# Expert-block pipeline of the Mamba + MoE kernel: exchange of PSUM banks m0 and m1, looser tensor-engine waits, and a new order of block work on the tensor and sync queues

A Trainium2 kernel in raw Bass, reviewed for correctness before it was run.

## The reference

~~~python
import numpy as np
import jax
import jax.numpy as jnp
def _softmax(x, axis=-1):
    return jax.nn.softmax(x, axis=axis)
def _gelu(x):
    return jax.nn.gelu(x, approximate=True)
def _silu(x):
    return jax.nn.silu(x)
def _sigmoid(x):
    return jax.nn.sigmoid(x)
def _layernorm(x, axis=-1, eps=1e-05):
    m = jnp.mean(x, axis=axis, keepdims=True)
    v = jnp.var(x, axis=axis, keepdims=True)
    return (x - m) / jnp.sqrt(v + eps)
def _scatter_add(tgt, idx, src, axis=0):
    return tgt.at[idx].add(src)
def _segment_sum(src, seg, n):
    return jax.ops.segment_sum(src, seg, n)
kernel_name = 'mk_prb_d1_jaxref_r4_14a4fa'
def setup_inputs(seed: int=0):
    np.random.seed(seed)
    _w = jnp.asarray
    def _L0_attn_setup():
        import math
        import jax, jax.numpy as jnp
        import numpy as np
        D_MODEL = 256
        D_STATE = 16
        D_CONV = 4
        EXPAND = 2
        D_INNER = D_MODEL * EXPAND
        B_SZ = 2
        L_SEQ = 512
        DT_MIN = 0.001
        DT_MAX = 0.1
        def _silu(v):
            return v * jax.nn.sigmoid(v)
        def _mamba(x, in_proj_w, conv_w, conv_b, x_proj_w, dt_proj_w, dt_proj_b, A_log, D, out_proj_w):
            xz = jnp.einsum('bld,ed->ble', x, in_proj_w)
            x_in, z = jnp.split(xz, 2, axis=-1)
            xc = jnp.swapaxes(x_in, 1, 2)
            xc = jax.lax.conv_general_dilated(xc, conv_w, window_strides=(1,), padding=[(D_CONV - 1, 0)], dimension_numbers=('NCH', 'OIH', 'NCH'), feature_group_count=D_INNER)
            xc = xc + conv_b[None, :, None]
            x_in = _silu(jnp.swapaxes(xc, 1, 2))
            dbc = jnp.einsum('bld,ed->ble', x_in, x_proj_w)
            delta_in = dbc[..., :D_INNER]
            Bp = dbc[..., D_INNER:D_INNER + D_STATE]
            Cp = dbc[..., D_INNER + D_STATE:]
            delta = jax.nn.softplus(jnp.einsum('bld,ed->ble', delta_in, dt_proj_w) + dt_proj_b)
            A = -jnp.exp(A_log)
            def step(h, inp):
                dt, bt, ct, xt = inp
                dA = jnp.exp(dt[:, :, None] * A[None])
                h = dA * h + dt[:, :, None] * bt[:, None, :] * xt[:, :, None]
                y = jnp.einsum('bds,bs->bd', h, ct) + D * xt
                return (h, y)
            tm = lambda a: jnp.swapaxes(a, 0, 1)
            h0 = jnp.zeros((x.shape[0], D_INNER, D_STATE), x.dtype)
            _, y = jax.lax.scan(step, h0, (tm(delta), tm(Bp), tm(Cp), tm(x_in)))
            y = jnp.swapaxes(y, 0, 1)
            return jnp.einsum('ble,de->bld', y * _silu(z), out_proj_w)
        key = jax.random.key(seed)
        ks = jax.random.split(key, 8)
        def lin(k, out_f, in_f):
            return jax.random.normal(k, (out_f, in_f), jnp.float32) / np.sqrt(in_f)
        x = jax.random.normal(ks[0], (B_SZ, L_SEQ, D_MODEL), jnp.float32)
        in_proj_w = lin(ks[1], 2 * D_INNER, D_MODEL)
        conv_w = jax.random.normal(ks[2], (D_INNER, 1, D_CONV), jnp.float32) / np.sqrt(D_CONV)
        conv_b = jnp.zeros((D_INNER,), jnp.float32)
        x_proj_w = lin(ks[3], 2 * D_STATE + D_INNER, D_INNER)
        dt_proj_w = lin(ks[4], D_INNER, D_INNER)
        dt = jnp.exp(jax.random.uniform(ks[5], (D_INNER,), jnp.float32) * (math.log(DT_MAX) - math.log(DT_MIN)) + math.log(DT_MIN))
        dt_proj_b = dt + jnp.log(-jnp.expm1(-dt))
        A_log = jnp.log(jnp.tile(jnp.arange(1, D_STATE + 1, dtype=jnp.float32), (D_INNER, 1)))
        D = jnp.ones((D_INNER,), jnp.float32)
        out_proj_w = lin(ks[6], D_MODEL, D_INNER)
        return dict(x=x, in_proj_w=in_proj_w, conv_w=conv_w, conv_b=conv_b, x_proj_w=x_proj_w, dt_proj_w=dt_proj_w, dt_proj_b=dt_proj_b, A_log=A_log, D=D, out_proj_w=out_proj_w)
    _L0_attn_in = _L0_attn_setup()
    def _L0_ffn_setup():
        import jax, jax.numpy as jnp
        import numpy as np
        TOP_K = 2
        key = jax.random.key(seed)
        k1, k2, k3, k4 = jax.random.split(key, 4)
        B, N, D, E, F = (4, 512, 256, 8, 1024)
        x = jax.random.normal(k1, (B, N, D), dtype=jnp.float32)
        gate_w = jax.random.normal(k2, (D, E), dtype=jnp.float32) * D ** (-0.5)
        w1 = jax.random.normal(k3, (E, D, F), dtype=jnp.float32) * D ** (-0.5)
        w2 = jax.random.normal(k4, (E, F, D), dtype=jnp.float32) * F ** (-0.5)
        return {'x': x, 'gate_w': gate_w, 'w1': w1, 'w2': w2}
    _L0_ffn_in = _L0_ffn_setup()
    _d = {'L0_attn_x': _L0_attn_in['x'], 'L0_attn_in_proj_w': _L0_attn_in['in_proj_w'], 'L0_attn_conv_w': _L0_attn_in['conv_w'], 'L0_attn_conv_b': _L0_attn_in['conv_b'], 'L0_attn_x_proj_w': _L0_attn_in['x_proj_w'], 'L0_attn_dt_proj_w': _L0_attn_in['dt_proj_w'], 'L0_attn_dt_proj_b': _L0_attn_in['dt_proj_b'], 'L0_attn_A_log': _L0_attn_in['A_log'], 'L0_attn_D': _L0_attn_in['D'], 'L0_attn_out_proj_w': _L0_attn_in['out_proj_w'], 'L0_ffn_gate_w': _L0_ffn_in['gate_w'], 'L0_ffn_w1': _L0_ffn_in['w1'], 'L0_ffn_w2': _L0_ffn_in['w2']}
    _x0 = _d['L0_attn_x']
    _d['L0_attn_x'] = jax.random.normal(jax.random.fold_in(jax.random.key(seed), 1), (1, 4096, 256), dtype=_x0.dtype)
    del _x0
    return _d
def reference(L0_attn_x, L0_attn_in_proj_w, L0_attn_conv_w, L0_attn_conv_b, L0_attn_x_proj_w, L0_attn_dt_proj_w, L0_attn_dt_proj_b, L0_attn_A_log, L0_attn_D, L0_attn_out_proj_w, L0_ffn_gate_w, L0_ffn_w1, L0_ffn_w2):
    def _L0_attn_ref(x, in_proj_w, conv_w, conv_b, x_proj_w, dt_proj_w, dt_proj_b, A_log, D, out_proj_w):
        import math
        import jax, jax.numpy as jnp
        import numpy as np
        D_MODEL = 256
        D_STATE = 16
        D_CONV = 4
        EXPAND = 2
        D_INNER = D_MODEL * EXPAND
        B_SZ = 2
        L_SEQ = 512
        DT_MIN = 0.001
        DT_MAX = 0.1
        def _silu(v):
            return v * jax.nn.sigmoid(v)
        def _mamba(x, in_proj_w, conv_w, conv_b, x_proj_w, dt_proj_w, dt_proj_b, A_log, D, out_proj_w):
            xz = jnp.einsum('bld,ed->ble', x, in_proj_w)
            x_in, z = jnp.split(xz, 2, axis=-1)
            xc = jnp.swapaxes(x_in, 1, 2)
            xc = jax.lax.conv_general_dilated(xc, conv_w, window_strides=(1,), padding=[(D_CONV - 1, 0)], dimension_numbers=('NCH', 'OIH', 'NCH'), feature_group_count=D_INNER)
            xc = xc + conv_b[None, :, None]
            x_in = _silu(jnp.swapaxes(xc, 1, 2))
            dbc = jnp.einsum('bld,ed->ble', x_in, x_proj_w)
            delta_in = dbc[..., :D_INNER]
            Bp = dbc[..., D_INNER:D_INNER + D_STATE]
            Cp = dbc[..., D_INNER + D_STATE:]
            delta = jax.nn.softplus(jnp.einsum('bld,ed->ble', delta_in, dt_proj_w) + dt_proj_b)
            A = -jnp.exp(A_log)
            def step(h, inp):
                dt, bt, ct, xt = inp
                dA = jnp.exp(dt[:, :, None] * A[None])
                h = dA * h + dt[:, :, None] * bt[:, None, :] * xt[:, :, None]
                y = jnp.einsum('bds,bs->bd', h, ct) + D * xt
                return (h, y)
            tm = lambda a: jnp.swapaxes(a, 0, 1)
            h0 = jnp.zeros((x.shape[0], D_INNER, D_STATE), x.dtype)
            _, y = jax.lax.scan(step, h0, (tm(delta), tm(Bp), tm(Cp), tm(x_in)))
            y = jnp.swapaxes(y, 0, 1)
            return jnp.einsum('ble,de->bld', y * _silu(z), out_proj_w)
        return _mamba(x, in_proj_w, conv_w, conv_b, x_proj_w, dt_proj_w, dt_proj_b, A_log, D, out_proj_w)
    def _L0_ffn_ref(x, gate_w, w1, w2):
        import jax, jax.numpy as jnp
        import numpy as np
        TOP_K = 2
        E = gate_w.shape[-1]
        gate_logits = jnp.einsum('bnd,de->bne', x, gate_w)
        gate_probs = jax.nn.softmax(gate_logits, axis=-1)
        top_k_probs, top_k_idx = jax.lax.top_k(gate_probs, TOP_K)
        top_k_weights = top_k_probs / jnp.sum(top_k_probs, axis=-1, keepdims=True)
        comb = jnp.sum(jax.nn.one_hot(top_k_idx, E, dtype=x.dtype) * top_k_weights[..., None], axis=2)
        h = jax.nn.gelu(jnp.einsum('bnd,edf->benf', x, w1))
        expert_out = jnp.einsum('benf,efd->bend', h, w2)
        output = jnp.einsum('bne,bend->bnd', comb, expert_out)
        return output
    x = L0_attn_x
    xn = _layernorm(x, axis=-1)
    x = x + _L0_attn_ref(xn, L0_attn_in_proj_w, L0_attn_conv_w, L0_attn_conv_b, L0_attn_x_proj_w, L0_attn_dt_proj_w, L0_attn_dt_proj_b, L0_attn_A_log, L0_attn_D, L0_attn_out_proj_w) + _L0_ffn_ref(xn, L0_ffn_gate_w, L0_ffn_w1, L0_ffn_w2)
    return x
_drawn_inputs = setup_inputs
def setup_inputs(seed=0):
    import zlib
    import numpy as np
    out = dict(_drawn_inputs(seed))
    spreads = {'L0_attn_conv_b': (0.0, 0.1), 'L0_attn_D': (1.0, 0.2)}
    factors = {}
    for name, (base, spread) in spreads.items():
        noise = np.random.default_rng([zlib.crc32(name.encode()), seed]).standard_normal(out[name].shape)
        drawn = base * np.exp(spread * noise) if base else spread * noise
        out[name] = jnp.asarray(drawn.astype(out[name].dtype))
    for name, factor in factors.items():
        out[name] = (out[name] * factor).astype(out[name].dtype)
    return out
~~~

## The kernel before

This version passed the check below.

Parts that the change does not touch are left out, as marked.

~~~python
from contextlib import ExitStack
import numpy as np
import concourse.bass as bass
from concourse import mybir
ALU = mybir.AluOpType
ACT = mybir.ActivationFunctionType
F32 = mybir.dt.float32
F32R = mybir.dt.float32r
I32 = mybir.dt.int32
AX_X = mybir.AxisListType.X
P = 128
L = 4096
D = 256
KD = D // P
DI = 512
CT = DI // P
S = 16
TAPS = 4
T = 256
NCH = L // T
TT = T // P
NT = L // P
SQ = 4
NQ = S // SQ
STEPS = CT * NQ
E = 8
F = 1024
FT = F // P
HF = F // 2
SLOTS = 72
GROUPS = NCH // 2
GS = 2 * STEPS
GM = SLOTS // (GROUPS - 2)
BLOCK_AT = [m * GS // GM for m in range(GM - 1)] + [GS - 4]
FOLD_FROM = GS - 4
AHEAD = 2
EPS = 1e-5
SP_CUT = 30.0
PJ_X, PJ_OUT, PJ_Z, PJ_DT, PJ_BC, PJ_SPREAD = 8, 10, 11, 13, 15, 16
PJ_HEAD = 15
# ... lines 41 to 58 left out
def mamba_moe_kernel(nc, x, in_wT, conv_w, conv_b, xp_w, bc_wT, dt_wT, dt_b, A_log, D_skip, out_wT,
                     gate_w, w1, w2, out):
    with ExitStack() as ctx:
        def sb(name, shape, dt=F32):
            return ctx.enter_context(nc.sbuf_tensor(name, shape, dt))
        def sem(name):
            return ctx.enter_context(nc.semaphore(name))
        xnT_d = nc.dram_tensor("xnT_d", [NCH, P, KD * T], F32, kind="Internal").ap()
        rows_d = nc.dram_tensor("rows_d", [(SLOTS + 8) * P, D], F32, kind="Internal").ap()
        yrows_d = nc.dram_tensor("yrows_d", [SLOTS * P, D], F32, kind="Internal").ap()
        mix_d = nc.dram_tensor("mix_d", [L, D], F32, kind="Internal").ap()
        w2s = sb("w2s", [P, E * FT * D])
        w1s = sb("w1s", [P, 3, KD, HF])
        w_in = sb("w_in", [P, KD, 2 * DI])
        w_dt = sb("w_dt", [P, CT, DI])
        w_bc = sb("w_bc", [P, CT, P])
        w_out = sb("w_out", [P, CT, D])
        ident = sb("ident", [P, P])
        pick = sb("pick", [P, 2 * S], F32R)
        a_neg = sb("a_neg", [P, CT, S])
# ... lines 79 to 81 left out
        dskip = sb("dskip", [P, CT])
        gw = sb("gw", [P, KD, E])
        bc = sb("bc", [P, 2, S, T])
        xnT = sb("xnT", [P, KD, T])
        xres = sb("xres", [P, TT, D])
        xraw = sb("xraw", [P, CT, TAPS - 1 + T])
# ... lines 88 to 95 left out
        bcr = sb("bcr", [P, T], F32R)
        xs = sb("xs", [P, 3, D])
        xsT = sb("xsT", [P, KD, P])
        hT = sb("hT", [P, FT, P])
        pos = sb("pos", [P, 2, NT], I32)
        wgt = sb("wgt", [P, 2, NT])
        slot_e = sb("slot_e", [P, SLOTS + AHEAD], I32)
        xc = dx
        xnT_all = w2s[:, 0:L * KD].rearrange("p (j k t) -> p j k t", k=KD, t=T)
        xn_all = w2s[:, L * KD:].rearrange("p (n d) -> p n d", d=D)
        xw_tmp = delta.rearrange("p a c t -> p (a c t)").rearrange("p (c j) -> p c j", c=CT)
        dtw_tmp = dx.rearrange("p a c t -> p (a c t)").rearrange("p (c j) -> p c j", c=CT)
        w1s_flat = w1s.rearrange("p r k f -> p (r k f)")
        hT_flat = hT.rearrange("p f n -> p (f n)")
        zeros = w1s_flat[:, 0:8 * D]
        stats = w1s_flat[:, 8 * D:8 * D + 6 * NT].rearrange("p (n k) -> p n k", k=6)
# ... lines 112 to 124 left out
        hs = ctx.enter_context(nc.psum_tensor("hs", [P, 2, SQ * T], F32))
        ysum = ctx.enter_context(nc.psum_tensor("ysum", [P, 512], F32))
        pj = ctx.enter_context(nc.psum_tensor("pj", [P, 512], F32))
        m0 = ctx.enter_context(nc.psum_tensor("m0", [P, 512], F32))
        m1 = ctx.enter_context(nc.psum_tensor("m1", [P, 512], F32))
# ... lines 130 to 154 left out
        ys_out = [sem(f"ys_out{i}") for i in range(3)]
        xsT_full, xsT_ready, h_full, h_act, y_full, y_ready = (
            sem("xsT_full"), sem("xsT_ready"), sem("h_full"), sem("h_act"), sem("y_full"), sem("y_ready"))
        pick_in = [sem(f"pick_in{i}") for i in range(4)]
        mix_in = [sem(f"mix_in{i}") for i in range(4)]
# ... lines 160 to 166 left out
        N_W = 12
        N_CONST = 6
        block = ctx.enter_context(nc.Block())
        @block.sync
        def _(sp):
# ... lines 172 to 179 left out
            for b in range(SLOTS // 8 + 1):
                nc.sync.dma_start(zview[b], zeros).then_inc(zero_stored, 16)
            sp.wait_ge(head_Tstore, 16 * NCH)
            def load_xnT(J):
                nc.sync.dma_start(xnT[:].rearrange("p k t -> p (k t)"),
                                  xnT_d[bass.ds(J, 1), :, :].rearrange("o p n -> (o p) n")).then_inc(xnT_in, 16)
            def expert_of(slot):
                return sp.value_load(slot_e[0:1, bass.ds(slot, 1)], min_val=0, max_val=E - 1)
            def load_w1(e, hf, ring):
                nc.sync.dma_start(w1s[:, ring].rearrange("p k f -> p (k f)"),
                                  w1[bass.ds(2 * e + hf, 1), :, :].rearrange("o p n -> (o p) n")).then_inc(w1_in[ring], 16)
            def load_rows(slot, ring):
                nc.sync.dma_start(xs[:, ring, :], rows_t[bass.ds(slot, 1), :, :].rearrange("o p d -> (o p) d")
                                  ).then_inc(xs_in[ring], 16)
            def load_w2(e):
                nc.sync.dma_start(w2s[:, e * FT * D:(e + 1) * FT * D], w2[e]).then_inc(w2_load, 16)
            def load_mix(n):
                b = n % 4
                sp.wait_ge(mix_out, 16 * (n // TT + 1))
                if n == 0:
                    for r in range(3):
                        sp.wait_ge(w1_in[r], 16 * (2 * SLOTS // 3 + 1))
                    sp.wait_ge(h_full, 2 * SLOTS + 2)
                wait(sp, fin_out[b], 16 * (n // 4))
                nc.sync.dma_start(fin[:, 3 * b, :], mix_t[:, n, :]).then_inc(mix_in[b], 16)
            def store_out(n):
                sp.wait_ge(fin_ready, n + 1)
                nc.sync.dma_start(out_t[:, n, :], fin[:, 3 * (n % 4), :]).then_inc(fin_out[n % 4], 16)
            load_xnT(1)
            sp.wait_ge(gate_done, NT)
            for e in range(E // 2):
                load_w2(e)
            def body(g, first=False, last=False):
                blocks = not (first or last)
                for kk in range(GS):
                    ci, k = kk // STEPS, kk % STEPS
                    J = 2 * g + ci
                    if k == 8 and not last:
                        sp.wait_ge(pj_full, pj_index(J, PJ_Z + 1) + 1)
                        load_xnT(J + 2)
                    if k == 7:
                        if not (first and ci == 0):
                            sp.wait_ge(pj_free, pj_index(J, PJ_OUT) + 1)
                            nc.sync.dma_start(mix_t[:, bass.ds(TT * (J - 1), TT), :], xres[:]).then_inc(mix_out, 16)
                    if k == 10:
                        wait(sp, mix_out, 16 * J)
                        nc.sync.dma_start(xres[:], x_t[:, bass.ds(TT * J, TT), :]).then_inc(xres_in, 16)
                    if blocks:
                        for m in range(GM):
                            block_io(g, kk, m)
                    if last:
                        if kk >= 4:
                            store_out(kk - 4)
                        if kk < NT - TT:
                            load_mix(kk)
            def block_io(g, kk, m):
                slot = GM * (g - 1) + m
                if kk == BLOCK_AT[m] + 1:
                    e, e_next = expert_of(slot + 1), expert_of(slot + 2)
                    sp.wait_ge(h_full, 2 * slot + 3)
                    load_w1(e, 1, (2 * m + 3) % 3)
                    sp.wait_ge(h_full, 2 * slot + 4)
                    load_w1(e_next, 0, (2 * m + 4) % 3)
                    sp.wait_ge(ys_out[(m + 2) % 3], 16 * (4 * (g - 1) + (m + 2) // 3 + 1))
                    load_rows(slot + 2, (m + 2) % 3)
                if kk == BLOCK_AT[m] + 3:
                    sp.wait_ge(y_ready, slot + 2)
                    nc.sync.dma_start(yrows_t[bass.ds(slot, 1), :, :].rearrange("o p d -> (o p) d"),
                                      xs[:, m % 3, :]).then_inc(ys_out[m % 3], 16)
            body(0, first=True)
            sp.wait_ge(route_ready, 1)
            e = expert_of(0)
            load_w1(e, 0, 0)
            load_w1(e, 1, 1)
            load_w1(expert_of(1), 0, 2)
            sp.wait_ge(scattered, 16 * 2 * NT)
            load_rows(0, 0)
            load_rows(1, 1)
            for r in range(3):
                sp.sem_inc(ys_out[r], 16)
            for e in range(E // 2, E):
                load_w2(e)
            with sp.Fori(1, GROUPS - 1) as g:
                body(g)
            body(GROUPS - 1, last=True)
            sp.wait_ge(pj_free, pj_index(NCH, PJ_OUT) + 1)
            nc.sync.dma_start(mix_t[:, TT * (NCH - 1):TT * NCH, :], xres[:]).then_inc(mix_out, 16)
            for n in range(NT - TT, NT):
                load_mix(n)
            for n in range(NT - 4, NT):
                store_out(n)
            for b in range(4):
                sp.wait_ge(fin_out[b], 16 * NT // 4)
            for r in range(AHEAD):
                sp.wait_ge(xs_in[r], 16 * (SLOTS // 3 + 1))
        @block.gpsimd
        def _(pool):
            nc.gpsimd.memset(zeros, 0.0).then_inc(zero_ready, 1)
            nc.gpsimd.memset(ident[:], 0.0)
            nc.gpsimd.memset(half[:, 0, 0:2 * P], 0.0)
            nc.gpsimd.memset(pickf, 0.0).then_inc(const_ready, 1)
            pool.wait_ge(const_ready, 1)
            nc.gpsimd.affine_select(out=ident[:], in_=ident[:], compare_op=ALU.not_equal, fill=1.0, base=0,
                                    pattern=[[-1, P]], channel_multiplier=1)
            nc.gpsimd.affine_select(out=upper, in_=upper, compare_op=ALU.is_ge, fill=1.0, base=0,
                                    pattern=[[-1, P]], channel_multiplier=1)
            nc.gpsimd.memset(ones, 1.0).then_inc(const_ready, 1)
            nc.gpsimd.affine_select(out=pickf, in_=pickf, compare_op=ALU.not_equal, fill=1.0, base=0,
                                    pattern=[[-1, 2 * S]], channel_multiplier=1).then_inc(const_ready, 1)
            pool.wait_ge(const_ready, 3)
            nc.gpsimd.affine_select(out=pickf, in_=pickf, compare_op=ALU.not_equal, fill=1.0, base=-2 * S,
                                    pattern=[[-1, 2 * S]], channel_multiplier=1).then_inc(const_ready, 1)
            nc.gpsimd.iota(em8i, pattern=[[1, E]], base=-E, channel_multiplier=0).then_inc(const_ready, 1)
            nc.gpsimd.iota(sloti, pattern=[[1, SLOTS]], base=0, channel_multiplier=0).then_inc(const_ready, 1)
            def scatter(n, c):
                nc.gpsimd.indirect_dma_start(
                    out=rows_d, out_offset=bass.IndirectOffsetOnAxis(ap=pos[:, c, n:n + 1], axis=0),
                    in_=xn_all[:, n, :], in_offset=None).then_inc(scattered, 16)
            def gather(n):
                b = n % 4
                wait(pool, fin_ready, n - 3)
                for c in range(2):
                    nc.gpsimd.indirect_dma_start(
                        out=fin[:, 3 * b + 1 + c, :], out_offset=None, in_=yrows_d,
                        in_offset=bass.IndirectOffsetOnAxis(ap=pos[:, c, n:n + 1], axis=0)).then_inc(pick_in[b], 16)
            def make_u(g, kk):
                ci, k = kk // STEPS, kk % STEPS
                J, c, q = 2 * g + ci, k // NQ, k % NQ
                K = GS * g + kk
# ... lines 309 to 317 left out
            def halve(g, kk):
                K = GS * g + kk
# ... lines 320 to 324 left out
            def gate(g, ci, c):
                J = 2 * g + ci
# ... lines 327 to 361 left out
        def _(act):
# ... lines 363 to 383 left out
            def copy_wm(jt):
                act.wait_ge(wm_full, jt + 1)
                nc.scalar.activation(w_dt[:, jt, :], (m0, m1)[jt % 2][:], ACT.Copy).then_inc(wm_free, 1)
            def copy_x(J, pair):
                act.wait_ge(pj_full, pj_ahead(J, PJ_X + pair) + 1)
# ... lines 389 to 445 left out
            def body(g, first=False, last=False):
                for kk in range(GS):
                    ci, k = kk // STEPS, kk % STEPS
                    J = 2 * g + ci
                    if not (last and kk == GS - 1):
                        decay(g if kk < GS - 1 else g + 1, (kk + 1) % GS)
                    if first and kk == 2:
                        act.wait_ge(gap_ready, 1)
                        nc.scalar.activation(small[3], small[3], ACT.Exp).then_inc(gap_exp, 1)
                    prep = not (last and ci == 1)
                    if k < 2:
                        spread_copy(J, 2 + k, first and ci == 0)
                    if prep:
                        if k == 2 or k == 3:
                            copy_x(J + 1, k - 2)
# ... lines 461 to 464 left out
                        if k >= 14:
                            spread_copy(J + 1, k - 14)
                    for m in range(GM):
                        if not (first or last) and kk == BLOCK_AT[m] + 1:
                            slot = GM * (g - 1) + m
                            act.wait_ge(y_full, slot + 1)
                            for hf in range(2):
                                act.wait_ge(h_full, 2 * slot + hf + 3)
                                nc.scalar.activation(
                                    hT[:, 4 * hf:4 * hf + 4, :].rearrange("p f n -> p (f n)"),
                                    (m1, m0)[hf][:], ACT.Gelu_apprx_tanh).then_inc(h_act, 1)
                            nc.scalar.preload_act_table_set("natural_log_exp_and_others")
            act.sem_inc(h_act, 2)
            body(0, first=True)
            with act.Fori(1, GROUPS - 1) as g:
# ... lines 480 to 482 left out
        def _(dve):
# ... lines 484 to 509 left out
            with dve.Fori(0, NT // 4) as i:
                for j in range(4):
                    row = xn_all[:, bass.ds(4 * i + j, 1), :].rearrange("p o d -> p (o d)")
                    nc.vector.tensor_scalar(row, row, mv[:, bass.ds(4 * i + j, 1), 0:1].rearrange("p o k -> p (o k)"),
                                            rstd[:, bass.ds(4 * i + j, 1)], ALU.subtract, ALU.mult
                                            ).then_inc(xn_ready, 1)
            def v(i):
                return w1s_flat[:, D * i:D * i + NT * E].rearrange("p (n e) -> p n e", e=E)
            lg = m1[:, 0:NT * E].rearrange("p (n e) -> p n e", e=E)
            shape = [P, NT, E]
            em8_b = em8.unsqueeze(1).broadcast_to(shape)
# ... lines 521 to 539 left out
            def place():
# ... lines 541 to 544 left out
                dve.wait_ge(prefix_ready, 1)
                below = m0[:, 0:256].rearrange("p (n e) -> p n e", e=E)
                total = m0[:, 256:512].rearrange("p (n e) -> p n e", e=E)
                for e in range(E):
                    ins = nc.vector.tensor_tensor_scan(v(6)[:, :, e], ones[:, 0:NT], total[:, :, e], 0.0, ALU.mult, ALU.add)
# ... lines 550 to 609 left out
            def skip_term(g, ci, c):
                J = 2 * g + ci
# ... lines 612 to 633 left out
            nc.vector.tensor_scalar(a_neg[:], a_neg[:], -1.0, None, ALU.mult).then_inc(a_ready, 1)
            copy_delta(0, 0, 0)
            copy_delta(0, 0, 1)
            cut(0, 0)
            split_bc(0)
            finish_delta(0, 0)
            def body(g, first=False, last=False):
                blocks = not (first or last)
                for kk in range(GS):
                    ci, k = kk // STEPS, kk % STEPS
                    J, c, q = 2 * g + ci, k // NQ, k % NQ
                    K = GS * g + kk
                    prep = not (last and ci == 1)
                    dve.wait_ge(exp_done, K + 1)
                    dve.wait_ge(u_done, K + 1)
                    at_zero = first and ci == 0
                    if not at_zero:
                        dve.wait_ge(carry_saved, K - STEPS + 1)
                    for s in range(SQ):
                        h = hs[:, kk % 2, s * T:(s + 1) * T]
                        start = 0.0 if at_zero else carry[:, c, SQ * q + s:SQ * q + s + 1]
                        ins = nc.vector.tensor_tensor_scan(h, h, u[:, kk % 2, s * T:(s + 1) * T], start, ALU.mult, ALU.add)
                    ins.then_inc(scan_done, 1)
                    if (first or last) and kk % 4 == 1 and not (first and kk == 1):
                        skip_term(g, (kk - 5) // STEPS, (kk // 4 - 1) % CT)
                    if not (first or last) and kk % 4 == 3:
                        skip_term(g, (kk - 7) // STEPS, (kk // 4 - 1) % CT)
                    if first and kk == 1:
                        choose()
                    if first and kk == 2:
                        place()
                    if k == 5 and not at_zero:
                        add_x(J - 1)
                    if prep:
                        if k == 4 or k == 5:
                            conv(J + 1, 1 - ci, k - 4)
                        if k == 8 or k == 10:
                            copy_delta(J + 1, 1 - ci, (k - 8) // 2)
                        if k == 10:
                            cut(J + 1, 1 - ci)
                        if k == 11:
                            split_bc(J + 1)
                        if k == 13:
                            finish_delta(J + 1, 1 - ci)
                    for m in range(GM):
                        if blocks and kk == BLOCK_AT[m]:
                            slot = GM * (g - 1) + m
                            dve.wait_ge(xsT_full, slot + 1)
                            dve.wait_ge(h_full, 2 * slot + 2)
                            nc.vector.tensor_copy(xsT[:].rearrange("p k n -> p (k n)"), m0[:, 0:KD * P]
                                                  ).then_inc(xsT_ready, 1)
                    if last and kk >= 3:
                        add_experts(kk - 3)
                    dve.wait_ge(scan_done, K + 1)
                    nc.vector.tensor_copy(carry[:, c, SQ * q:SQ * q + SQ],
                                          hs[:, kk % 2, :].rearrange("p (s t) -> p s t", s=SQ)[:, :, T - 1]
                                          ).then_inc(carry_saved, 1)
                    if c == 0:
                        dve.wait_ge(pj_free, spread_use(J, q, 3) + 1)
                    if blocks or (first and kk - 2 >= FOLD_FROM) or (last and kk < 2):
                        dve.wait_ge(half_done, K - 1 - FOLD_FROM)
                    else:
                        wait(dve, sum_done, K - 1)
                    nc.vector.tensor_tensor(prod[:, kk % 2, :], hs[:, kk % 2, :],
                                            bc[:, 1, SQ * q:SQ * q + SQ, :].rearrange("p s t -> p (s t)"),
                                            ALU.mult).then_inc(mul_done, 1)
                    for m in range(GM):
                        if blocks and kk == BLOCK_AT[m] + 2:
                            slot = GM * (g - 1) + m
                            dve.wait_ge(y_full, slot + 2)
                            nc.vector.tensor_copy(xs[:, m % 3, :], m1[:, 0:D]).then_inc(y_ready, 1)
            dve.sem_inc(y_ready, 1)
            body(0, first=True)
            with dve.Fori(1, GROUPS - 1) as g:
                body(g)
            body(GROUPS - 1, last=True)
            skip_term(GROUPS - 1, 1, CT - 1)
            add_x(NCH - 1)
            for n in range(GS - 3, NT):
                add_experts(n)
        @block.tensor
        def _(pe):
            def head_transpose(J):
                wait(pe, head_Tcopy, J - 3)
                for tt in range(TT):
                    pe.wait_ge(xn_ready, TT * J + tt + 1)
                    for kd in range(KD):
                        ins = nc.tensor.transpose(hs_bank(J)[:, kd * T + tt * P:kd * T + tt * P + P],
                                                  xn_all[:, TT * J + tt, kd * P:kd * P + P], ident[:])
                ins.then_inc(head_T, 1)
            def merge(jt):
                wait(pe, wm_free, jt - 1)
                for it in range(CT):
                    ins = nc.tensor.matmul((m0, m1)[jt % 2][:], xw_tmp[:, it, P * jt:P * jt + P], dtw_tmp[:, it, :],
                                           start=(it == 0), stop=(it == CT - 1))
                ins.then_inc(wm_full, 1)
            def logits(n):
                if n == 0:
                    pe.wait_ge(head_Tcopy, NCH)
                    pe.wait_ge(wm_free, CT)
                for kd in range(KD):
                    ins = nc.tensor.matmul(m1[:, E * n:E * n + E], xnT_all[:, n // TT, kd, P * (n % TT):P * (n % TT) + P],
                                           gw[:, kd, :], start=(kd == 0), stop=(kd == KD - 1))
                ins.then_inc(gate_done, 1)
            def prefixes():
                pe.wait_ge(mask_ready, 1)
                mask = w1s_flat[:, 5 * D:5 * D + NT * E]
                nc.tensor.matmul(m0[:, 0:256], upper, mask, start=True, stop=True)
                nc.tensor.matmul(m0[:, 256:512], ones, mask, start=True, stop=True).then_inc(prefix_ready, 1)
            def in_proj(J, r, m):
                wait(pe, pj_free, pj_ahead(J, r))
                rows = xnT
                if isinstance(J, int) and J == 0:
                    rows = xnT_all[:, 0]
                elif m == 0:
                    pe.wait_ge(xnT_in, 16 * J)
                for j in range(2):
                    for kd in range(KD):
                        ins = nc.tensor.matmul(pj[:, T * j:T * j + T], w_in[:, kd, P * (m + j):P * (m + j + 1)],
                                               rows[:, kd, :], start=(kd == 0), stop=(kd == KD - 1))
                ins.then_inc(pj_full, 1)
            def delta_proj(J, ci, pair):
                wait(pe, pj_free, pj_ahead(J, PJ_DT + pair))
                if pair == 0:
                    pe.wait_ge(xin_ready, CT * (J + 1))
                for j in range(2):
                    e0 = P * (2 * pair + j)
                    for c in range(CT):
                        ins = nc.tensor.matmul(pj[:, T * j:T * j + T], w_dt[:, c, e0:e0 + P], xin[:, ci, c, :],
                                               start=(c == 0), stop=(c == CT - 1))
                ins.then_inc(pj_full, 1)
            def bc_proj(J, ci):
                wait(pe, pj_free, pj_ahead(J, PJ_BC))
                for c in range(CT):
                    ins = nc.tensor.matmul(pj[:, 0:T], w_bc[:, c, :], xin[:, ci, c, :],
                                           start=(c == 0), stop=(c == CT - 1))
                ins.then_inc(pj_full, 1)
            def spread(J, q, i):
                wait(pe, pj_free, spread_use(J, q, i))
                for j in range(2):
                    row = S * (i // 2) + SQ * q + 2 * (i % 2) + j
                    ins = nc.tensor.matmul(pj[:, T * j:T * j + T], pick[:, row:row + 1].broadcast_to([P, P]), bcr[:],
                                           start=True, stop=True)
                ins.then_inc(pj_full, 1)
            def out_proj(J, ci):
                wait(pe, pj_free, pj_index(J + 1, PJ_OUT))
                pe.wait_ge(gated, CT * (J + 1))
                for tt in range(TT):
                    for c in range(CT):
                        ins = nc.tensor.matmul(pj[:, D * tt:D * tt + D], gz[:, ci, c, P * tt:P * tt + P], w_out[:, c, :],
                                               start=(c == 0), stop=(c == CT - 1))
                ins.then_inc(pj_full, 1)
            def sum_states(g, kk, folded):
                K = GS * g + kk
                q = kk % NQ
                if folded:
                    pe.wait_ge(half_done, K - FOLD_FROM + 1)
                else:
                    pe.wait_ge(mul_done, K + 1)
                if q == 0:
                    wait(pe, y_skip, 2 * CT * g + kk // NQ)
                n = 2 if folded else 4
                for j in range(n):
                    src = half[:, kk % 4, T * j:T * j + T] if folded else prod[:, kk % 2, T * j:T * j + T]
                    ins = nc.tensor.matmul(ysum[:, 0:T], ident[:], src,
                                           start=(q == 0 and j == 0), stop=(q == NQ - 1 and j == n - 1))
                ins.then_inc(sum_done, 1)
            def block_T(g, m):
                slot = GM * (g - 1) + m
                pe.wait_ge(xs_in[m % 3], 16 * (4 * (g - 1) + m // 3 + 1))
                pe.wait_ge(h_act, 2 * slot + 2)
                for kd in range(KD):
                    ins = nc.tensor.transpose(m0[:, P * kd:P * kd + P], xs[:, m % 3, P * kd:P * kd + P], ident[:])
                ins.then_inc(xsT_full, 1)
            def block_h(g, m, i):
                slot = GM * (g - 1) + m
                hf = i // 2
                if i == 0:
                    pe.wait_ge(y_ready, slot + 1)
                    pe.wait_ge(xsT_ready, slot + 1)
                hi = 2 * m + hf
                if i % 2 == 0:
                    pe.wait_ge(w1_in[hi % 3], 16 * (8 * (g - 1) + hi // 3 + 1))
                for f in (2 * (i % 2), 2 * (i % 2) + 1):
                    for kd in range(KD):
                        ins = nc.tensor.matmul((m1, m0)[hf][:, P * f:P * f + P], w1s[:, hi % 3, kd, P * f:P * f + P],
                                               xsT[:, kd, :], start=(kd == 0), stop=(kd == KD - 1))
                if i % 2 == 1:
                    ins.then_inc(h_full, 1)
            def block_y(g, m, i, e):
                slot = GM * (g - 1) + m
                if i == 0:
                    pe.wait_ge(h_act, 2 * slot + 4)
                for f in (2 * i, 2 * i + 1):
                    ins = nc.tensor.matmul(m1[:, 0:D], hT[:, f, :], w2s[:, bass.ds(e * (FT * D) + f * D, D)],
                                           start=(f == 0), stop=(f == FT - 1))
                if i == 3:
                    ins.then_inc(y_full, 1)
            def block_quarter(g, kk, i, e):
                for m in range(GM):
                    if kk == BLOCK_AT[m] + 1:
                        block_h(g, m, i)
                    if kk == BLOCK_AT[m] + 2:
                        block_y(g, m, i, e)
            pe.wait_ge(const_ready, N_CONST)
            pe.wait_ge(w_first, 32)
            head_transpose(0)
            pe.wait_ge(head_Tcopy, 1)
            in_proj(0, PJ_X, 0)
            head_transpose(1)
            head_transpose(2)
            in_proj(0, PJ_X + 1, 2)
            head_transpose(3)
            head_transpose(4)
            in_proj(0, PJ_Z, 4)
            pe.wait_ge(w_load, 16 * N_W)
            for jt in range(CT):
                merge(jt)
            in_proj(0, PJ_Z + 1, 6)
            for J in range(5, NCH):
                head_transpose(J)
            delta_proj(0, 0, 0)
            for n in range(4):
                logits(n)
            delta_proj(0, 0, 1)
            for n in range(4, 8):
                logits(n)
            bc_proj(0, 0)
            pe.wait_ge(pick_ready, 1)
            for i in range(8):
                for n in range(8 + 3 * i, 11 + 3 * i):
                    logits(n)
                if i == 0:
                    pe.wait_ge(pj_free, pj_ahead(0, PJ_BC) + 1)
                spread(0, i // 4, i % 4)
            def body(g, first=False, last=False):
                blocks = not (first or last)
                for kk in range(GS):
                    ci, k = kk // STEPS, kk % STEPS
                    J = 2 * g + ci
                    prep = not (last and ci == 1)
                    e = None
                    if blocks:
                        for m in range(GM):
                            if kk == BLOCK_AT[m] + 2:
                                e = pe.value_load(slot_e[0:1, bass.ds(GM * (g - 1) + m, 1)], min_val=0, max_val=E - 1)
                    if first and kk == 2:
                        prefixes()
                    if blocks:
                        for m in range(GM):
                            if kk == BLOCK_AT[m]:
                                block_T(g, m)
                    for i in range(4):
                        if k < 2:
                            spread(J, 2 + k, i)
                        if prep and k >= 14:
                            spread(J + 1, k - 14, i)
                        if blocks:
                            block_quarter(g, kk, i, e)
                    if prep and (k == 2 or k == 3):
                        in_proj(J + 1, PJ_X + k - 2, 2 * (k - 2))
                    if k == 5 and not (first and ci == 0):
                        out_proj(J - 1, 1 - ci)
                    if prep:
                        if k == 6:
                            in_proj(J + 1, PJ_Z, 4)
                        if k == 7:
                            in_proj(J + 1, PJ_Z + 1, 6)
                        if k == 8 or k == 10:
                            delta_proj(J + 1, 1 - ci, (k - 8) // 2)
                        if k == 11:
                            bc_proj(J + 1, 1 - ci)
                    if blocks:
                        if kk < 3:
                            sum_states(g - 1, kk - 3 + GS, True)
                        else:
                            sum_states(g, kk - 3, True)
                    if first:
                        if 1 <= kk <= FOLD_FROM:
                            sum_states(g, kk - 1, False)
                        if kk - 3 >= FOLD_FROM:
                            sum_states(g, kk - 3, True)
                    if last:
                        if kk == 0:
                            sum_states(g - 1, GS - 3, True)
                            sum_states(g - 1, GS - 2, True)
                        if kk == 1:
                            sum_states(g - 1, GS - 1, True)
                        if kk >= 1:
                            sum_states(g, kk - 1, False)
            pe.sem_inc(h_full, 2)
            pe.sem_inc(y_full, 1)
            body(0, first=True)
            pe.wait_ge(w2_load, 16 * E)
            with pe.Fori(1, GROUPS - 1) as g:
                body(g)
            body(GROUPS - 1, last=True)
            sum_states(GROUPS - 1, GS - 1, False)
            out_proj(NCH - 1, 1)
_INS = {
    "x": (L, D), "in_wT": (D, 2 * DI), "conv_w": (DI, 1, TAPS), "conv_b": (DI,), "xp_w": (DI, DI),
    "bc_wT": (DI, 2 * S), "dt_wT": (DI, DI), "dt_b": (DI,), "A_log": (DI, S), "D_skip": (DI,),
    "out_wT": (DI, D), "gate_w": (D, E), "w1": (2 * E, P, KD * HF), "w2": (E, P, FT * D),
}
def kernel(L0_attn_x, L0_attn_in_proj_w, L0_attn_conv_w, L0_attn_conv_b, L0_attn_x_proj_w, L0_attn_dt_proj_w,
           L0_attn_dt_proj_b, L0_attn_A_log, L0_attn_D, L0_attn_out_proj_w, L0_ffn_gate_w, L0_ffn_w1, L0_ffn_w2):
    import concourse.bacc as bacc
    from concourse.bass_utils import run_bass_kernel_spmd
    w1 = np.asarray(L0_ffn_w1).reshape(E, KD, P, 2, HF).transpose(0, 3, 2, 1, 4).reshape(2 * E, P, KD * HF)
    w2 = np.asarray(L0_ffn_w2).reshape(E, FT, P, D).transpose(0, 2, 1, 3).reshape(E, P, FT * D)
    xp = np.asarray(L0_attn_x_proj_w)
    arrays = {
        "x": np.asarray(L0_attn_x).reshape(L, D), "in_wT": np.asarray(L0_attn_in_proj_w).T,
        "conv_w": L0_attn_conv_w, "conv_b": L0_attn_conv_b, "xp_w": xp[:DI], "bc_wT": xp[DI:].T,
        "dt_wT": np.asarray(L0_attn_dt_proj_w).T, "dt_b": L0_attn_dt_proj_b, "A_log": L0_attn_A_log,
        "D_skip": L0_attn_D, "out_wT": np.asarray(L0_attn_out_proj_w).T, "gate_w": L0_ffn_gate_w, "w1": w1, "w2": w2,
    }
    arrays = {k: np.ascontiguousarray(a) for k, a in arrays.items()}
    nc = bacc.Bacc("TRN2", target_bir_lowering=False, num_devices=1)
    aps = [nc.dram_tensor(k, shape, F32, kind="ExternalInput").ap() for k, shape in _INS.items()]
    out = nc.dram_tensor("out", (L, D), F32, kind="ExternalOutput").ap()
    mamba_moe_kernel(nc, *aps, out)
# ... lines 956 to 958 left out
~~~

## The change

The transposed rows of a slot move to bank `m1` and the expert output to `m0`. The transpose of the next slot then needs only the first GELU of the current one, and the first half of `block_h` no longer waits for the previous output to be copied out. On the tensor engine, the projections that feed the scan are issued ahead of the block quarters. On the sync queue, the block work is split into loads and stores, with the loads of a step issued first so that weights and rows arrive early.

~~~diff
--- before.py
+++ after.py
@@ -225,15 +225,17 @@
                         wait(sp, mix_out, 16 * J)
                         nc.sync.dma_start(xres[:], x_t[:, bass.ds(TT * J, TT), :]).then_inc(xres_in, 16)
                     if blocks:
                         for m in range(GM):
-                            block_io(g, kk, m)
+                            block_loads(g, kk, m)
+                        for m in range(GM):
+                            store_block(g, kk, m)
                     if last:
                         if kk >= 4:
                             store_out(kk - 4)
                         if kk < NT - TT:
                             load_mix(kk)
-            def block_io(g, kk, m):
+            def block_loads(g, kk, m):
                 slot = GM * (g - 1) + m
                 if kk == BLOCK_AT[m] + 1:
                     e, e_next = expert_of(slot + 1), expert_of(slot + 2)
                     sp.wait_ge(h_full, 2 * slot + 3)
@@ -241,8 +243,10 @@
                     sp.wait_ge(h_full, 2 * slot + 4)
                     load_w1(e_next, 0, (2 * m + 4) % 3)
                     sp.wait_ge(ys_out[(m + 2) % 3], 16 * (4 * (g - 1) + (m + 2) // 3 + 1))
                     load_rows(slot + 2, (m + 2) % 3)
+            def store_block(g, kk, m):
+                slot = GM * (g - 1) + m
                 if kk == BLOCK_AT[m] + 3:
                     sp.wait_ge(y_ready, slot + 2)
                     nc.sync.dma_start(yrows_t[bass.ds(slot, 1), :, :].rearrange("o p d -> (o p) d"),
                                       xs[:, m % 3, :]).then_inc(ys_out[m % 3], 16)
@@ -679,9 +683,9 @@
                         if blocks and kk == BLOCK_AT[m]:
                             slot = GM * (g - 1) + m
                             dve.wait_ge(xsT_full, slot + 1)
                             dve.wait_ge(h_full, 2 * slot + 2)
-                            nc.vector.tensor_copy(xsT[:].rearrange("p k n -> p (k n)"), m0[:, 0:KD * P]
+                            nc.vector.tensor_copy(xsT[:].rearrange("p k n -> p (k n)"), m1[:, 0:KD * P]
                                                   ).then_inc(xsT_ready, 1)
                     if last and kk >= 3:
                         add_experts(kk - 3)
                     dve.wait_ge(scan_done, K + 1)
@@ -700,9 +704,9 @@
                     for m in range(GM):
                         if blocks and kk == BLOCK_AT[m] + 2:
                             slot = GM * (g - 1) + m
                             dve.wait_ge(y_full, slot + 2)
-                            nc.vector.tensor_copy(xs[:, m % 3, :], m1[:, 0:D]).then_inc(y_ready, 1)
+                            nc.vector.tensor_copy(xs[:, m % 3, :], m0[:, 0:D]).then_inc(y_ready, 1)
             dve.sem_inc(y_ready, 1)
             body(0, first=True)
             with dve.Fori(1, GROUPS - 1) as g:
                 body(g)
@@ -800,18 +804,19 @@
                 ins.then_inc(sum_done, 1)
             def block_T(g, m):
                 slot = GM * (g - 1) + m
                 pe.wait_ge(xs_in[m % 3], 16 * (4 * (g - 1) + m // 3 + 1))
-                pe.wait_ge(h_act, 2 * slot + 2)
+                pe.wait_ge(h_act, 2 * slot + 1)
                 for kd in range(KD):
-                    ins = nc.tensor.transpose(m0[:, P * kd:P * kd + P], xs[:, m % 3, P * kd:P * kd + P], ident[:])
+                    ins = nc.tensor.transpose(m1[:, P * kd:P * kd + P], xs[:, m % 3, P * kd:P * kd + P], ident[:])
                 ins.then_inc(xsT_full, 1)
             def block_h(g, m, i):
                 slot = GM * (g - 1) + m
                 hf = i // 2
                 if i == 0:
+                    pe.wait_ge(xsT_ready, slot + 1)
+                if i == 2:
                     pe.wait_ge(y_ready, slot + 1)
-                    pe.wait_ge(xsT_ready, slot + 1)
                 hi = 2 * m + hf
                 if i % 2 == 0:
                     pe.wait_ge(w1_in[hi % 3], 16 * (8 * (g - 1) + hi // 3 + 1))
                 for f in (2 * (i % 2), 2 * (i % 2) + 1):
@@ -824,9 +829,9 @@
                 slot = GM * (g - 1) + m
                 if i == 0:
                     pe.wait_ge(h_act, 2 * slot + 4)
                 for f in (2 * i, 2 * i + 1):
-                    ins = nc.tensor.matmul(m1[:, 0:D], hT[:, f, :], w2s[:, bass.ds(e * (FT * D) + f * D, D)],
+                    ins = nc.tensor.matmul(m0[:, 0:D], hT[:, f, :], w2s[:, bass.ds(e * (FT * D) + f * D, D)],
                                            start=(f == 0), stop=(f == FT - 1))
                 if i == 3:
                     ins.then_inc(y_full, 1)
             def block_quarter(g, kk, i, e):
@@ -882,15 +887,8 @@
                     if blocks:
                         for m in range(GM):
                             if kk == BLOCK_AT[m]:
                                 block_T(g, m)
-                    for i in range(4):
-                        if k < 2:
-                            spread(J, 2 + k, i)
-                        if prep and k >= 14:
-                            spread(J + 1, k - 14, i)
-                        if blocks:
-                            block_quarter(g, kk, i, e)
                     if prep and (k == 2 or k == 3):
                         in_proj(J + 1, PJ_X + k - 2, 2 * (k - 2))
                     if k == 5 and not (first and ci == 0):
                         out_proj(J - 1, 1 - ci)
@@ -902,8 +900,15 @@
                         if k == 8 or k == 10:
                             delta_proj(J + 1, 1 - ci, (k - 8) // 2)
                         if k == 11:
                             bc_proj(J + 1, 1 - ci)
+                    for i in range(4):
+                        if k < 2:
+                            spread(J, 2 + k, i)
+                        if prep and k >= 14:
+                            spread(J + 1, k - 14, i)
+                        if blocks:
+                            block_quarter(g, kk, i, e)
                     if blocks:
                         if kk < 3:
                             sum_states(g - 1, kk - 3 + GS, True)
                         else:
~~~

## The check

The check is the build for the chip, then a run in the instruction-level simulator with its race detector on. The run must end, and the outputs must be finite and agree with the reference within bounds. The ways it can end:

A. it passes
B. a data race: two accesses to the same memory (SBUF, PSUM or DRAM) that nothing orders, a PSUM bank conflict among them
C. a semaphore race: a wait that different increments can meet, or an increment or clear that is not ordered with a wait and can change what the wait sees
D. deadlock or hang: instructions wait on each other for ever, whether the build finds the cycle, the simulator stops, or the run times out
E. NaN or inf turns up in an output or on the way
F. wrong values: finite, but they differ from the reference by more than the check allows
G. a read of memory that was never written or still holds another tile's data, or an access out of bounds
H. the build refuses the kernel: no space, an operand or instruction that the hardware rules do not allow, or a check of the builder such as low-precision accumulation
I. the chip stops the program with an error

## The review, before the run

Constants: `GM` = 72 // 6 = 12 and `GS` = 32, so `BLOCK_AT` = [0, 2, 5, 8, 10, 13, 16, 18, 21, 24, 26, 28]. The gap to the next block is 2 at m = 0, 3, 6, 9 and 10, and 3 at the other m inside a group.

**Bank m1.** `block_T(slot)` waits `h_act >= 2*slot + 1`. With the initial 2, that value is reached when the first GELU of slot-1 has read `m1`, so the bank is free. VectorE copies `m1` to `xsT` after `xsT_full`. `block_h` writes `m1` only after `xsT_ready >= slot + 1`. Safe.

**Bank m0.** `block_y` waits `h_act >= 2*slot + 4`, so both GELUs are done. The second half of `block_h` overwrites `m0` after `y_ready >= slot + 1`, which means that the previous output has been copied. That wait now stands at `i == 2`, the first write of `m0`. Safe.

**First block trip.** `m0` and `m1` last held the prefix sums and the logits. `load_rows(0, 0)` follows `scattered`, which needs the positions from `place()`, and `block_T` waits on `xs_in`. Ordered.

**xsT and hT.** The VectorE copy still waits `h_full >= 2*slot + 2`. The GELUs still wait `y_full >= slot + 1`. Safe.

**Tensor order.** The spreads run at k = 0, 1, 14 and 15; the projections run at k = 2, 3, 5, 6, 7, 8, 10 and 11. Moving the quarter loop therefore leaves the order of `pj` uses, and so its counts, unchanged. The projections now precede the blocks, which matches the visible part of ScalarE's body, where `copy_x` stands before the GELUs.

**Sync queue, the place that deserves the least trust.** The loads of block m run at `BLOCK_AT[m] + 1` and the store of block m at `BLOCK_AT[m] + 3`. Where the gap is 2, the loads of m+1 and the store of m fall in the same kk. The old single loop over m issued the store of m first, then the loads of m+1. The new code runs every `block_loads` before any `store_block`.

`block_loads` ends with `sp.wait_ge(ys_out[(m + 2) % 3], 16 * (4 * (g - 1) + (m + 2) // 3 + 1))`. It is about to refill the `xs` ring entry of slot-1, so it waits for the store of slot-1.

Take g = 1, kk = 3:
- `block_loads(1, 3, 1)` waits for `h_full` 5 and 6, which PE reaches in kk = 3 without needing the sync queue any further.
- It then waits `ys_out[0] >= 16 * (0 + 1 + 1)` = 32.
- `ys_out[0]` holds 16 from `sp.sem_inc(ys_out[r], 16)`.
- The next visible increment is the DMA of `store_block(1, 3, 0)`, the store of slot 0, which stands after this wait on the same in-order queue.

The sync queue is waiting for a DMA that it has not yet issued. No other engine can issue it, so the wait never ends.

The wait at kk = 1 (m = 0) needs only `ys_out[2] >= 16`, which the initial increment meets, so kk = 3 of the first looped group is the first such place. The same pattern would recur at m = 4, 7, 10 and 11.

The other engines then run dry. Rows for slot 3 are never loaded, so `block_T(1, 3)` waits on `xs_in[0]` for ever, and VectorE and ScalarE stop behind it.

**Other failures.** No shape, dtype or operand rule changes. The transposes and matmuls of the blocks are fp32 and each stays within one bank. The traced bank accesses before kk = 3 are ordered, so no race should be reported first.

Chances: A 2%, B 2%, C 1%, D 92%, E 0.5%, F 1%, G 1%, H 0.5%, I 0%.

Forecast: D

## The result

The version deadlocked.

~~~text
DeadlockException: Deadlock detected!
simulate(): machine quiescent with 11 timeline(s) still parked — deadlock:
  core 0 I-1558: parked on SemWait { wait: SyncWait { sync_type: semaphore, id: 139, ant_name: Some("mul_done"), wait_mode: sem_ge_reg, wait_value: None, wait_reg: Some("Pool_tmp_1553") }, receive_overhead_ns: 8 }
  core 0 I-2689: parked on SemWait { wait: SyncWait { sync_type: semaphore, id: 139, ant_name: Some("mul_done"), wait_mode: sem_ge_reg, wait_value: None, wait_reg: Some("Activation_tmp_2686") }, receive_overhead_ns: 8 }
  core 0 I-2690: parked on DeviceAcquire { device: Engine { engine: Activation, component: WAIT_STAGE }, role: OTHER, parts: DeviceParts { mask: 65535, mode: 0 } }
  core 0 I-2691: parked on DeviceAcquire { device: Engine { engine: Activation, component: WAIT_STAGE }, role: OTHER, parts: DeviceParts { mask: 65535, mode: 0 } }
  core 0 I-2692: parked on DeviceAcquire { device: Engine { engine: Activation, component: WAIT_STAGE }, role: OTHER, parts: DeviceParts { mask: 65535, mode: 0 } }
  core 0 I-2694: parked on DeviceAcquire { device: Engine { engine: Activation, component: WAIT_STAGE }, role: OTHER, parts: DeviceParts { mask: 65535, mode: 0 } }
  core 0 I-4504: parked on SemWait { wait: SyncWait { sync_type: semaphore, id: 144, ant_name: Some("pj_full"), wait_mode: sem_ge_reg, wait_value: None, wait_reg: Some("DVE_tmp_4501") }, receive_overhead_ns: 7 }
  core 0 I-4505: parked on DeviceAcquire { device: Engine { engine: DVE, component: WAIT_STAGE }, role: OTHER, parts: DeviceParts { mask: 65535, mode: 0 } }
  core 0 I-8456: parked on SemWait { wait: SyncWait { sync_type: semaphore, id: 166, ant_name: Some("ys_out0"), wait_mode: sem_ge_reg, wait_value: None, wait_reg: Some("SP_tmp_295") }, receive_overhead_ns: 0 }
  core 0 I-8589: parked on DeviceAcquire { device: Engine { engine: DVE, component: WAIT_STAGE }, role: OTHER, parts: DeviceParts { mask: 65535, mode: 0 } }
  core 0 I-8641: parked on SemWait { wait: SyncWait { sync_type: semaphore, id: 163, ant_name: Some("xs_in0"), wait_mode: sem_ge_reg, wait_value: None, wait_reg: Some("PE_tmp_6770") }, receive_overhead_ns: 12 }
  Core 0: SP waits for an instruction of its own.
  The program has branches, so an instruction said to be still to come may never run.
  Core 0: SP is stuck at I-8456 (FusedRegOps, just before kernel.py:192): ys_out0 (Sem166) is 16 and must be >= 32. SP I-308 (DMACopy, kernel.py:251) would add 16, but comes 3 instructions after this wait, on the same engine; 3 more instructions would add to it.
[cut]
~~~

## The repair

A later version passed the same check. Against the failing version:

~~~diff
--- before.py
+++ after.py
@@ -223,31 +223,36 @@
                             nc.sync.dma_start(mix_t[:, bass.ds(TT * (J - 1), TT), :], xres[:]).then_inc(mix_out, 16)
                     if k == 10:
                         wait(sp, mix_out, 16 * J)
                         nc.sync.dma_start(xres[:], x_t[:, bass.ds(TT * J, TT), :]).then_inc(xres_in, 16)
                     if blocks:
                         for m in range(GM):
                             block_loads(g, kk, m)
                         for m in range(GM):
                             store_block(g, kk, m)
+                        for m in range(GM):
+                            block_rows(g, kk, m)
                     if last:
                         if kk >= 4:
                             store_out(kk - 4)
                         if kk < NT - TT:
                             load_mix(kk)
             def block_loads(g, kk, m):
                 slot = GM * (g - 1) + m
                 if kk == BLOCK_AT[m] + 1:
                     e, e_next = expert_of(slot + 1), expert_of(slot + 2)
                     sp.wait_ge(h_full, 2 * slot + 3)
                     load_w1(e, 1, (2 * m + 3) % 3)
                     sp.wait_ge(h_full, 2 * slot + 4)
                     load_w1(e_next, 0, (2 * m + 4) % 3)
+            def block_rows(g, kk, m):
+                slot = GM * (g - 1) + m
+                if kk == BLOCK_AT[m] + 1:
                     sp.wait_ge(ys_out[(m + 2) % 3], 16 * (4 * (g - 1) + (m + 2) // 3 + 1))
                     load_rows(slot + 2, (m + 2) % 3)
             def store_block(g, kk, m):
                 slot = GM * (g - 1) + m
                 if kk == BLOCK_AT[m] + 3:
                     sp.wait_ge(y_ready, slot + 2)
                     nc.sync.dma_start(yrows_t[bass.ds(slot, 1), :, :].rearrange("o p d -> (o p) d"),
                                       xs[:, m % 3, :]).then_inc(ys_out[m % 3], 16)
             body(0, first=True)
~~~

## Which parts matter

Each of these was run through the same check:

- only the part of the repair at lines 245 to 245 (from `sp.wait_ge(ys_out[(m + 2) % 3], 16 * (4 * (g - 1) + (m + 2) // 3 + 1))`) of the failing version: deadlocked, as before

## Why

**The fault.** The change splits `block_io` in two and runs the halves in separate loops. Every `block_loads(g, kk, m)` of a step now precedes every `store_block(g, kk, m)`. `block_loads` still holds a wait on a store, just before `load_rows`:

`sp.wait_ge(ys_out[(m + 2) % 3], 16 * (4 * (g - 1) + (m + 2) // 3 + 1))`

That wait protects the `xs` ring entry that `load_rows(slot + 2, (m + 2) % 3)` will overwrite. The entry last held slot - 1, so the wait asks for the store of slot - 1.

Loads of block m run at `BLOCK_AT[m] + 1`, and the store of block m runs at `BLOCK_AT[m] + 3`. `BLOCK_AT` begins 0, 2, 5, 8. For m = 1 the loads fall in kk = 3, and so does the store of m = 0.

**The arithmetic, g = 1, kk = 3.**
- The load of m = 1 needs `ys_out[0] >= 16 * (0 + 1 + 1)` = 32.
- `ys_out[0]` holds 16, from `sp.sem_inc(ys_out[r], 16)`.
- The next 16 come from `store_block(1, 3, 0)`, which stands after the wait on the same in-order queue.

In code order the waiter comes first and the holder second, both on SP, so SP waits for itself. The tool says so: `ys_out0 (Sem166) is 16 and must be >= 32`. It places the DMA that would add 16 `3 instructions after this wait, on the same engine`.

In the version before, one loop over m issued the store of m = 0 and then the loads of m = 1. The same wait was then met.

**The other parked engines.** `load_rows(3, 0)` is never issued, so `xs_in[0]` has only the 16 of `load_rows(0, 0)`. `block_T(1, 3)` at kk = 8 needs 32, which matches PE's parked wait on `xs_in0`. `block_T` precedes `delta_proj` in PE's step, so VectorE lacks its `pj_full`. GpSimd and ScalarE then lack `mul_done`. The exact VectorE, ScalarE and GpSimd wait lines are in parts left out, so that tail is read from the order of the visible calls.

**The repair.** It moves the `ys_out` wait and `load_rows` into `block_rows`. A third loop calls `block_rows` after `store_block`. The `w1` loads stay ahead of the store, while the wait now follows the store it needs. The order of the store before the wait on it is restored, so this is a cure and does not merely silence the check. The repaired version passed.

Both pieces of the repair are needed. The run with only the piece at line 245 still deadlocked. By reading, that piece defines `block_rows` without calling it, so no rows after slot 1 are loaded and `block_T(1, 2)` would wait on `xs_in[2]`. That run's message is not shown. The calls alone would name a function that does not exist (not run).

**Not involved.** The exchange of `m0` and `m1`, the looser `h_act` and `y_ready` waits and the later quarter loop on PE stand unchanged in the version that passed. Running `store_block` before `block_loads` would also put the store ahead of the wait, but it would delay the weight loads behind the store.

## On a chip

A chip would hang too by the code's own logic: SP would sit in a wait whose only remaining increments come from DMAs later in its own instruction stream. The Trainium skill's page "Debugging Trainium Hangs" lists an unsatisfiable set of semaphore waits as a cause of kernel hangs. No chip run is shown.

## The review in hindsight

The review was right in letter and in cause. The deciding step was to tabulate `BLOCK_AT` and find where the gap is 2: "the loads of m+1 and the store of m fall in the same kk". It then put numbers on the first such place, g = 1, kk = 3, with `ys_out[0]` at 16 against 32. The tool printed the same pair of values.

It also checked that the wait at kk = 1 is met by the initial increment. It traced the starved engines to `block_T(1, 3)` on `xs_in[0]`, where PE was in fact parked.

It rightly cleared the bank exchange and the loosened PE waits, which stayed as they were in the version that passed.

## What to carry to other kernels

When one loop that mixes waits and signals is split into several loops on one in-order queue, list for each wait the instruction that meets it. If that instruction is on the same queue, confirm that it still comes earlier; if it is on another engine, confirm that it does not depend on later work of this queue. Do it for the steps where two pipeline stages of different blocks coincide, because uneven spacing such as `BLOCK_AT` can make only some steps fail. When loads are moved earlier, separate those that refill a buffer still to be drained by a later instruction of the same queue from those that do not, and keep the waits of both; here the weight loads could go first and the row loads could not.
